# A change to a kernel

A Trainium2 kernel in Tile. Each change is traced through the code before it is run; then its result is given, and at the end why.

## The inputs

From the reference program:

~~~python
kernel_name = 'mk_conv_preact_d2_conv_nhwc128_a2a4be'
~~~

The reference program's inputs, by name, type and shape:

~~~text
x: float32 [1, 256, 256, 128]
L0_conv_ln_scale: float32 [128]
L0_conv_ln_bias: float32 [128]
L0_conv_Wq: float32 [128, 128]
L0_conv_Wk: float32 [128, 128]
L0_conv_Wv: float32 [128, 128]
L0_conv_Wb: float32 [128, 4]
L0_conv_Wg: float32 [128, 128]
L0_conv_Wo: float32 [128, 128]
L1_conv_w_in: float32 [512, 128]
L1_conv_conv_w: float32 [256, 1, 3, 3]
L1_conv_conv_b: float32 [256]
L1_conv_x_proj_w: float32 [4, 40, 256]
L1_conv_dt_w: float32 [4, 256, 8]
L1_conv_dt_b: float32 [4, 256]
L1_conv_A_logs: float32 [1024, 16]
L1_conv_Ds: float32 [1024]
L1_conv_ln_w: float32 [256]
L1_conv_ln_b: float32 [256]
L1_conv_w_out: float32 [128, 256]
~~~

## The kernel

This version passes the check below. Parts that the changes do not touch are left out, as marked.

~~~python
import math
from contextlib import ExitStack
import numpy as np
import concourse.bass as bass
import concourse.tile as tile
from concourse import mybir
from concourse._compat import with_exitstack
F32 = mybir.dt.float32
AF = mybir.ActivationFunctionType
ALU = mybir.AluOpType
AX = mybir.AxisListType
PSUM = bass.MemoryType.PSUM
ds = bass.ds
P = 128
N = 256
NT = N * N
C = 128
H, HD = 4, 32
DI = 256
NH = DI // P
DS = 16
DR = 8
KD = 4
RC = DR + DS
T = 512
BLK = 2048
NB = NT // BLK
SPB = BLK // T
EPS = 1e-5
def bcast(ap, axis, shape):
    return ap.unsqueeze(axis).to_broadcast(shape)
class Consts:
    pass
def load_consts(tc, pool, io):
    nc = tc.nc
    c = Consts()
    c.ident = pool.tile([P, P], F32, name="ident")
    nc.sync.dma_start(out=c.ident, in_=io["c_ident"])
    c.group = pool.tile([P, P], F32, name="group")
    nc.sync.dma_start(out=c.group, in_=io["c_group"])
    c.eps = pool.tile([P, 1], F32, name="eps")
    nc.vector.memset(c.eps, EPS)
    c.gn1 = pool.tile([P, 2], F32, name="gn1")
    c.gn2 = pool.tile([P, 2], F32, name="gn2")
    return c
def finish_group_stats(tc, pool, psum, c, stats, gn):
    nc = tc.nc
    mv = pool.tile([P, 2], F32, name="mv")
    nc.vector.bn_aggr(mv, stats)
    ps = psum.tile([P, 2], F32, name="gps")
    nc.tensor.matmul(ps[:, 0:1], c.group, mv[:, 0:1], start=True, stop=True)
    nc.vector.tensor_copy(gn[:, 0:1], ps[:, 0:1])
    d = pool.tile([P, 1], F32, name="d")
    nc.vector.tensor_tensor(d, mv[:, 0:1], gn[:, 0:1], ALU.subtract)
    t = pool.tile([P, 1], F32, name="t")
    nc.vector.scalar_tensor_tensor(t, d, d, mv[:, 1:2], ALU.mult, ALU.add)
    ps2 = psum.tile([P, 2], F32, name="gps")
    nc.tensor.matmul(ps2[:, 0:1], c.group, t, start=True, stop=True)
    sd = pool.tile([P, 1], F32, name="sd")
    nc.scalar.activation(sd, ps2[:, 0:1], AF.Sqrt, bias=c.eps)
    nc.vector.reciprocal(gn[:, 1:2], sd)
def group_stats(tc, io, c):
    nc = tc.nc
    x = io["x"].rearrange("b h w c -> (b h w) c")
    with tc.tile_pool(name="a_sb", bufs=3) as sb, tc.tile_pool(name="a_st", bufs=1) as one, tc.tile_pool(
        name="a_ps", bufs=3, space=PSUM
    ) as psum, tc.tile_pool(name="a_ps1", bufs=1, space=PSUM) as psum1:
        stats = one.tile([P, NT // T, 6], F32, name="stats")
        for b in range(NB):
            xb = sb.tile([P, BLK // P, C], F32, name="xb")
            nc.sync.dma_start(out=xb, in_=x[b * BLK : (b + 1) * BLK, :].rearrange("(j p) c -> p j c", p=P))
            xt = sb.tile([P, BLK], F32, name="xt")
            for s in range(SPB):
                ps = psum.tile([P, T], F32, name="ps")
# ... lines 75 to 80 left out
def pair_norm(tc, io, c):
    nc = tc.nc
    with tc.tile_pool(name="b_w", bufs=1) as wp, tc.tile_pool(name="b_io", bufs=3) as iop, tc.tile_pool(
        name="b_sb", bufs=3
    ) as sb, tc.tile_pool(name="b_cen", bufs=4, space=PSUM) as pcen, tc.tile_pool(
        name="b_ps", bufs=2, space=PSUM
    ) as psum:
        center = wp.tile([P, P], F32, name="center")
        nc.sync.dma_start(out=center, in_=io["c_center"])
        mean = wp.tile([P, P], F32, name="mean")
        nc.sync.dma_start(out=mean, in_=io["c_mean"])
        wb = wp.tile([P, H], F32, name="wb")
        nc.sync.dma_start(out=wb, in_=io["Wb"])
        lns = wp.tile([P, 2], F32, name="lns")
# ... lines 95 to 97 left out
        off = psum.tile([P, T], F32, name="var")
        nc.tensor.matmul(off[:, 0:1], center, c.gn1[:, 0:1], start=True, stop=True)
        cb = wp.tile([P, 1], F32, name="cb")
        nc.vector.tensor_scalar(cb, off[:, 0:1], -1.0, None, ALU.mult)
        n = NT // T
        xts, zns, bis, cens, sqs, rss, cs = {}, {}, {}, {}, {}, {}, {}
        def load(b):
            if b < NB:
                xts[b] = iop.tile([P, BLK], F32, name="xt")
                nc.sync.dma_start(out=xts[b], in_=io["xT"][:, b * BLK : (b + 1) * BLK])
        def part(i):
            return i // SPB, slice(i % SPB * T, (i % SPB + 1) * T)
        def centered(i):
            b, cs = part(i)
            if i % SPB == 0:
                load(b + 2)
            cens[i] = pcen.tile([P, T], F32, name="cen")
            nc.tensor.matmul(cens[i], center, xts[b][:, cs], start=True, stop=True)
            sqs[i] = sb.tile([P, T], F32, name="sq")
            nc.scalar.activation(sqs[i], cens[i], AF.Square, bias=cb)
        def deviation(i):
            var = psum.tile([P, T], F32, name="var")
            nc.tensor.matmul(var, mean, sqs.pop(i), start=True, stop=True)
            rs = rss[i] = sb.tile([P, T], F32, name="rs")
            nc.scalar.activation(rs, var, AF.Ln, bias=c.eps)
            nc.scalar.activation(rs, rs, AF.Exp, scale=-0.5)
        def scaled(i):
            b, cs = part(i)
            if i % SPB == 0:
                zns[b] = iop.tile([P, BLK], F32, name="zn")
                bis[b] = iop.tile([H, BLK], F32, name="bi")
            zr = sb.tile([P, T], F32, name="zr")
            nc.vector.scalar_tensor_tensor(zr, cens.pop(i), cb, rss.pop(i), ALU.add, ALU.mult)
            nc.gpsimd.tensor_scalar(zns[b][:, cs], zr, lns[:, 0:1], lns[:, 1:2], ALU.mult, ALU.add)
        def biased(i):
            b, cs = part(i)
            pb = psum.tile([P, T], F32, name="pb")
            nc.tensor.matmul(pb[0:H, :], wb, zns[b][:, cs], start=True, stop=True)
            nc.vector.tensor_copy(bis[b][:, cs], pb[0:H, :])
            if i % SPB == SPB - 1:
                nc.sync.dma_start(out=io["znT"][:, b * BLK : (b + 1) * BLK], in_=zns.pop(b))
                nc.sync.dma_start(out=io["bias"][:, b * BLK : (b + 1) * BLK], in_=bis.pop(b))
        with tc.manual_schedule():
            load(0)
            load(1)
            for i in range(n + 3):
                for ahead, step in enumerate((centered, deviation, scaled, biased)):
                    if 0 <= i - ahead < n:
                        step(i - ahead)
                if i == 0:
                    nc.scalar.preload_act_table_set("natural_log_exp_and_others")
def attention(tc, io, c):
    nc = tc.nc
    NJ = N // P
    GB = 4
    RB = BLK // N
    with tc.tile_pool(name="c_w", bufs=1) as wp, tc.tile_pool(name="c_io", bufs=2) as iop, tc.tile_pool(
        name="c_sb", bufs=2
    ) as sb, tc.tile_pool(name="c_a", bufs=4) as ap, tc.tile_pool(
        name="c_pj", bufs=1, space=PSUM
    ) as pj, tc.tile_pool(name="c_sc", bufs=2, space=PSUM) as pscore, tc.tile_pool(
        name="c_tp", bufs=2, space=PSUM
    ) as ptr, tc.tile_pool(name="c_o", bufs=1, space=PSUM) as po:
        w = {}
        for name in ("Wq", "Wk", "Wv", "Wg", "Wo"):
            w[name] = wp.tile([P, P], F32, name=name)
            nc.sync.dma_start(out=w[name], in_=io[name])
        bias = wp.tile([P, NJ, H, N], F32, name="bias")
        for jt in range(NJ):
            for h in range(H):
                nc.sync.dma_start(
                    out=bias[:, jt, h, :],
                    in_=io["bias"][h].rearrange("(t j k) -> t j k", t=NJ, k=N)[jt],
                )
        with tc.For_i(0, NB // GB, 1, name="rows") as it:
            zts, xts, gates, x1s, sts, qkvs, ats, gos, ans = {}, {}, {}, {}, {}, {}, {}, {}, {}
            def block(g):
                zts[g] = iop.tile([P, BLK], F32, name="zt")
                nc.sync.dma_start(out=zts[g], in_=io["znT"][:, ds(it * (GB * BLK) + g * BLK, BLK)])
                xts[g] = iop.tile([P, BLK], F32, name="xt")
                nc.sync.dma_start(out=xts[g], in_=io["xT"][:, ds(it * (GB * BLK) + g * BLK, BLK)])
                gates[g] = iop.tile([P, BLK], F32, name="gate")
                for s in range(SPB):
                    cs = slice(s * T, (s + 1) * T)
                    pg = pj.tile([P, T], F32, name="pj")
                    nc.tensor.matmul(pg, w["Wg"], zts[g][:, cs], start=True, stop=True)
                    nc.scalar.activation(gates[g][:, cs], pg, AF.Sigmoid)
                x1s[g] = iop.tile([P, BLK], F32, name="x1")
                sts[g] = iop.tile([P, SPB, 6], F32, name="st")
            def project(g, s):
                zt = zts[g]
                cs = slice(s * T, (s + 1) * T)
                pq = pj.tile([P, T], F32, name="pj")
                nc.tensor.matmul(pq, w["Wq"], zt[:, cs], start=True, stop=True)
                qs = sb.tile([P, T], F32, name="qs")
                nc.scalar.activation(qs, pq, AF.Copy, scale=1.0 / math.sqrt(HD))
                pk = pj.tile([P, T], F32, name="pj")
                nc.tensor.matmul(pk, w["Wk"], zt[:, cs], start=True, stop=True)
                kt = sb.tile([P, T], F32, name="kt")
                nc.vector.tensor_copy(kt, pk)
                pv = pj.tile([P, T // P, P], F32, name="pj")
                for m in range(T // P):
                    nc.tensor.matmul(
                        pv[:, m, :], zt[:, s * T + m * P : s * T + (m + 1) * P], w["Wv"], start=True, stop=True
                    )
                v = sb.tile([P, T // P, P], F32, name="v")
                nc.vector.tensor_copy(v, pv)
                qkvs[g, s] = qs, kt, v
            def scores(g, s, r):
                qs, kt, _ = qkvs[g, s]
                sc = [ap.tile([P, H, N], F32, name="sc") for _ in range(NJ)]
                nm = [ap.tile([P, H], F32, name="nm") for _ in range(NJ)]
                for hh in range(H // 2):
                    ps = pscore.tile([P, 2, T], F32, name="ps")
                    for jt in range(NJ):
                        for e in range(2):
                            hs = slice((hh * 2 + e) * HD, (hh * 2 + e + 1) * HD)
                            nc.tensor.matmul(
                                ps[:, e, jt * N : (jt + 1) * N],
                                qs[hs, r * N + jt * P : r * N + (jt + 1) * P],
                                kt[hs, r * N : (r + 1) * N],
                                start=True,
                                stop=True,
                            )
                    for e in range(2):
                        h = hh * 2 + e
                        for jt in range(NJ):
                            nc.vector.tensor_tensor_reduce(
                                sc[jt][:, h, :],
                                ps[:, e, jt * N : (jt + 1) * N],
                                bias[:, jt, h, :],
                                -1.0,
                                3.0e38,
                                ALU.add,
                                ALU.min,
                                nm[jt][:, h : h + 1],
                            )
                ans[g, s, r] = []
                for jt in range(NJ):
                    ex = ap.tile([P, H, N], F32, name="ex")
                    sm = ap.tile([P, H], F32, name="sm")
                    for h in range(H):
                        nc.scalar.activation(
                            ex[:, h, :],
                            sc[jt][:, h, :],
                            AF.Exp,
                            scale=-1.0,
                            bias=nm[jt][:, h : h + 1],
                            accum_out=sm[:, h : h + 1],
                        )
                    rs = ap.tile([P, H], F32, name="rs")
                    nc.vector.reciprocal(rs, sm)
                    an = ap.tile([P, H, N], F32, name="an")
                    nc.gpsimd.tensor_tensor(an, ex, bcast(rs, 2, [P, H, N]), ALU.mult)
                    ans[g, s, r].append(an)
            def turn(g, s, r):
                at = sb.tile([P, H, NJ, N], F32, name="at")
                for jt, an in enumerate(ans.pop((g, s, r))):
                    for hh in range(H // 2):
                        tp = ptr.tile([P, 2, NJ, P], F32, name="tp")
                        for h in range(2):
                            for k in range(NJ):
                                nc.tensor.transpose(
                                    tp[:, h, k, :], an[:, hh * 2 + h, k * P : (k + 1) * P], c.ident
                                )
                        to = at[:, hh * 2 : hh * 2 + 2, :, jt * P : (jt + 1) * P]
                        if hh:
                            nc.vector.tensor_copy(to, tp)
                        else:
                            nc.scalar.copy(to, tp)
                return at
            def values(at, go, g, s, r):
                v = qkvs[g, s][2]
                pso = po.tile([P, N], F32, name="pso")
                for h in range(H):
                    hs = slice(h * HD, (h + 1) * HD)
                    for k in range(NJ):
                        nc.tensor.matmul(
                            pso[hs, :], v[:, r * NJ + k, hs], at[:, h, k, :], start=(k == 0), stop=(k == NJ - 1)
                        )
                g0 = s * T + r * N
                nc.vector.tensor_tensor(go[:, r * N : (r + 1) * N], pso, gates[g][:, g0 : g0 + N], ALU.mult)
            def residual(go, g, s):
                cs = slice(s * T, (s + 1) * T)
                pw = pj.tile([P, T], F32, name="pj")
                nc.tensor.matmul(pw, w["Wo"], go, start=True, stop=True)
                nc.vector.tensor_tensor(x1s[g][:, cs], pw, xts[g][:, cs], ALU.add)
                nc.vector.bn_stats(sts[g][:, s, :], x1s[g][:, cs])
            rows = [(g, s, r) for g in range(GB) for s in range(SPB) for r in range(T // N)]
            def begin(g, s, r):
                if s == 0 and r == 0:
                    block(g)
                if r == 0:
                    project(g, s)
                scores(g, s, r)
            begin(*rows[0])
            for n, (g, s, r) in enumerate(rows):
                if n + 1 < len(rows):
                    begin(*rows[n + 1])
                if r == 0:
                    gos[g, s] = sb.tile([P, T], F32, name="go")
                at = turn(g, s, r)
                values(at, gos[g, s], g, s, r)
                if r == T // N - 1:
                    residual(gos.pop((g, s)), g, s)
                    if s == SPB - 1:
                        nc.sync.dma_start(out=io["x1T"][:, ds(it * (GB * BLK) + g * BLK, BLK)], in_=x1s[g])
                        nc.sync.dma_start(
                            out=io["stats2"][:, ds(it * (GB * SPB * 6) + g * SPB * 6, SPB * 6)],
                            in_=sts[g].rearrange("p a b -> p (a b)"),
                        )
    with tc.tile_pool(name="c_st", bufs=1) as one, tc.tile_pool(name="c_ps", bufs=1, space=PSUM) as psum1:
        stats = one.tile([P, NT // T * 6], F32, name="stats")
        nc.sync.dma_start(out=stats, in_=io["stats2"])
        finish_group_stats(tc, one, psum1, c, stats, c.gn2)
def conv(tc, io, c):
    nc = tc.nc
    R = 8
    RT = R * N
    QJ = T // P
    corners = (0, 2, 6, 8)
    others = (1, 3, 4, 5, 7)
    with tc.tile_pool(name="d_w", bufs=1) as wp, tc.tile_pool(name="d_in", bufs=2) as inp, tc.tile_pool(
        name="d_sb", bufs=2
    ) as sb, tc.tile_pool(name="d_out", bufs=2) as op, tc.tile_pool(name="d_ps", bufs=3, space=PSUM) as psum, tc.tile_pool(
        name="d_pd", bufs=1, space=PSUM
    ) as pdp:
        win = wp.tile([P, DI], F32, name="win")
        nc.sync.dma_start(out=win, in_=io["w_inT"][:, 0:DI])
        w4 = wp.tile([P, 4, DI], F32, name="w4")
# ... lines 328 to 330 left out
        cw = wp.tile([P, 9, NH], F32, name="cw")
        nc.sync.dma_start(out=cw, in_=io["conv_wT"].rearrange("t (h p) -> p t h", p=P))
        cb = wp.tile([P, NH], F32, name="cb")
        nc.sync.dma_start(out=cb, in_=io["conv_b"].rearrange("(h p) -> p h", p=P))
        xpc = wp.tile([P, NH, KD * RC], F32, name="xpc")
        nc.sync.dma_start(out=xpc, in_=io["x_proj_c"].rearrange("(h p) r -> p h r", p=P))
        xpb = wp.tile([P, NH, KD * DS], F32, name="xpb")
        nc.sync.dma_start(out=xpb, in_=io["x_proj_b"].rearrange("(h p) r -> p h r", p=P))
        dsk = wp.tile([P, KD, DI], F32, name="dsk")
        nc.sync.dma_start(out=dsk.rearrange("p k d -> p (k d)"), in_=io["Ds"].partition_broadcast(P))
        sk = wp.tile([P, DI], F32, name="sk")
        nc.vector.tensor_reduce(sk, dsk.rearrange("p k d -> p d k"), AX.X, ALU.add)
        for b in range(N // R):
# ... lines 344 to 346 left out
            raw = inp.tile([P, R + 2, N], F32, name="raw")
# ... lines 348 to 351 left out
            pad = inp.tile([P, R + 2, N + 2], F32, name="pad")
# ... lines 353 to 367 left out
            xi = inp.tile([P, NH, R + 2, N + 2], F32, name="xi")
            nc.gpsimd.memset(xi[:, :, :, 0:1], 0.0)
            nc.gpsimd.memset(xi[:, :, :, N + 1 : N + 2], 0.0)
            for r in range(0, R + 2, rr):
                for h in range(NH):
                    rows = min(rr, R + 2 - r)
                    pi = psum.tile([P, T], F32, name="ps").rearrange("p (r w) -> p r w", w=N)[:, 0:rows, :]
# ... lines 375 to 378 left out
            xk = op.tile([P, RT // P, DI], F32, name="xk")
            y0 = op.tile([P, RT // P, DI], F32, name="y0")
            bk = op.tile([P, KD, RT // P, DS], F32, name="bk")
            dc = op.tile([P, RT], F32, name="dc")
            for q in range(RT // T):
                qs = slice(q * QJ, (q + 1) * QJ)
                xc = sb.tile([P, NH, T], F32, name="xc")
                for h in range(NH):
                    ps = psum.tile([P, T], F32, name="ps")
# ... lines 388 to 396 left out
                    acc = sb.tile([P, T], F32, name="acc")
# ... lines 398 to 407 left out
                    sg = sb.tile([P, T], F32, name="sg")
                    nc.scalar.activation(sg, acc, AF.Sigmoid, bias=cb[:, h : h + 1])
                    nc.vector.scalar_tensor_tensor(xc[:, h, :], acc, cb[:, h : h + 1], sg, ALU.add, ALU.mult)
                pd = pdp.tile([P, T], F32, name="pd")
# ... lines 412 to 416 left out
                pb = pdp.tile([P, QJ, KD * DS], F32, name="pb")
# ... lines 418 to 423 left out
                pt = pdp.tile([P, QJ, DI], F32, name="pt")
# ... lines 425 to 435 left out
def swap(tc, io, src, dst):
    nc = tc.nc
    B = 128
    Q = 16
    PR = KD // 2 * RC
    s = io[src].rearrange("p (i h w) -> i p h w", h=B, w=N)
    d = io[dst].rearrange("p (w i h) -> i p w h", i=N // B, h=B)
    with tc.tile_pool(name=f"s_{dst}", bufs=1) as sb:
        for j in range(N // B):
            a = sb.tile([P, B, B], F32, name="a")
# ... lines 446 to 451 left out
            o = sb.tile([P, B, B], F32, name="o")
            for n, q in enumerate(range(0, B, Q)):
# ... lines 454 to 458 left out
                for i in range(N // B):
                    nc.scalar.dma_start(
                        out=d[i, :, j * B + q : j * B + q + Q, :], in_=o[i * PR : (i + 1) * PR, q : q + Q, :]
                    )
def turned(nc, c, out, in_, start, stop):
    nc.tensor.matmul(out, in_, c.ident, is_transpose=True, start=start, stop=stop, skip_group_check=True)
def scans(tc, io, c):
    nc = tc.nc
    TB = 1024
    NJ = TB // P
    LAG = 3
    HS = 6
    DA = 6
    LOOP = 18 if N == 256 else 6
    PB = T // DI
    with tc.tile_pool(name="e_w", bufs=1) as wp, tc.tile_pool(name="e_1", bufs=1) as sb1, tc.tile_pool(
        name="e_2", bufs=2
    ) as sb2, tc.tile_pool(name="e_ps", bufs=1, space=PSUM) as psum:
        dtw = wp.tile([P, KD, DI], F32, name="dtw")
        nc.sync.dma_start(out=dtw[0:DR], in_=io["dt_wT"])
        nc.sync.dma_start(out=dtw[DR : DR + 1].rearrange("o k d -> o (k d)"), in_=io["dt_b"].rearrange("(o k) d -> o (k d)", o=1))
        A = wp.tile([P, KD * NH, DS], F32, name="A")
# ... lines 481 to 483 left out
        state = wp.tile([P, DS, NH], F32, name="state")
        def ring(name, n, shape, pool=wp):
            return [pool.tile(shape, F32, name=f"{name}{i}") for i in range(n)]
        DJ = NJ // 2
# ... lines 488 to 502 left out
        def mm():
            count[0] += 1
            return mms[count[0] % 2]
        class Scan:
            def __init__(self, x, k):
                self.x, self.k = x, k
                self.across = k % 2 == 1
                self.back = k >= 2
                rows = io["dcT" if self.across else "dc0"][self.back * RC : (self.back + 1) * RC, :]
                self.dt, self.C = rows[0:DR], rows[DR:RC]
        class Block:
            def __init__(self, S, b, it=0):
                self.S, self.b, self.it = S, b, it
                self.n = S.x * (NT // TB) + b
                self.delta, self.dxt, self.bt = (r[b % 2] for r in (deltas, dxts, bts))
                self.y, self.xk, self.dt = ybs[0], xks[0], dts[0]
                self.pieces = None
                self.free, self.started = set(), set()
            def where(self, unit=1):
                n = TB // unit
                if self.S.back:
                    return ds((NT - TB * (self.b + 1)) // unit - self.it * (LOOP * n), n)
                return ds(self.b * n + self.it * (LOOP * n), n)
            def rows(self, of):
                if not self.S.across:
                    return of[self.where(), :].rearrange("(j p) c -> p j c", p=P)
                of = of.rearrange("(g p w) c -> p g w c", p=P, w=N)
                return of[:, :, self.where(N), :].rearrange("p g w c -> p g (w c)")
            def slot(self, j):
                G, W = N // P, TB // N
                return (j % G) * W + j // G if self.S.across else j
            def as_rows(self, tile):
                return tile.rearrange("p (g w) c -> p g (w c)", g=N // P) if self.S.across else tile
            def in_order(self, tile, i, n):
                G, W = N // P, TB // N
                if self.S.across:
                    return tile.rearrange("p (g w) c -> p w g c", g=G)[:, i * W // n : (i + 1) * W // n]
                return tile[:, i * NJ // n : (i + 1) * NJ // n, :].rearrange("p (w g) c -> p w g c", g=G)
            def load(self):
                nc.sync.dma_start(out=self.dt[0:DR, :], in_=self.S.dt[:, self.where()])
            def load_tokens(self):
                nc.sync.dma_start(out=self.as_rows(self.bt), in_=self.rows(io["bk"][self.S.k]))
                nc.sync.dma_start(out=self.as_rows(self.xk), in_=self.rows(io["xk"]))
            def advance(self, now, after):
                if self.pieces is None:
                    self.pieces = begin(self)
                while self.pieces and self.pieces[0][:2] <= (now, after):
                    _, _, f, *args = self.pieces.pop(0)
                    f(*args)
        def begin(B):
            k = B.S.k
            B.pu, B.e = {}, None
            def rate(h):
                if B.e is None:
                    B.e = sb1.tile([P, NH, TB], F32, name="e")
                pu = B.pu[h] = mm()
                for q in range(0, TB, T):
                    nc.tensor.matmul(
                        pu[:, q : q + T],
                        dtw[0 : DR + 1, k, h * P : (h + 1) * P],
                        B.dt[0 : DR + 1, q : q + T],
                        start=True,
                        stop=True,
                    )
            def size(h):
                nc.scalar.activation(B.e[:, h, :], B.pu[h], AF.Abs)
            def exp():
                nc.scalar.activation(B.e, B.e, AF.Exp, scale=-1.0)
            def log():
                B.lw = sb1.tile([P, NH, TB], F32, name="lw")
                nc.scalar.activation(B.lw, B.e, AF.Ln, bias=1.0)
            def one_plus():
                B.w = sb1.tile([P, NH, TB], F32, name="w")
                nc.scalar.activation(B.w, B.e, AF.Identity, bias=1.0)
            def rest():
                nc.scalar.activation(B.w, B.w, AF.Identity, scale=-1.0, bias=1.0)
            def less(h):
                nc.gpsimd.tensor_tensor(B.lw[:, h, :], B.lw[:, h, :], B.w[:, h, :], ALU.add)
            def log1p(h):
                nc.gpsimd.tensor_tensor(B.lw[:, h, :], B.lw[:, h, :], B.e[:, h, :], ALU.add)
            def softplus(h):
                nc.vector.scalar_tensor_tensor(B.delta[:, h, :], B.pu[h], 0.0, B.lw[:, h, :], ALU.max, ALU.add)
            def turn_rate(i):
                B.pt = mm().rearrange("p (j d) -> p j d", d=DI)
                for j in range(NJ // 2):
                    for h in range(NH):
                        at = (i * NJ // 2 + j) * P
                        nc.tensor.transpose(B.pt[:, j, h * P : (h + 1) * P], B.delta[:, h, at : at + P], c.ident)
            def times_x(i):
                G = N // P
                nc.vector.tensor_tensor(
                    B.dxt[:, i * NJ // 2 : (i + 1) * NJ // 2, :].rearrange("p (w g) c -> p w g c", g=G),
                    B.pt.rearrange("p (w g) c -> p w g c", g=G),
                    B.in_order(B.xk, i, 2),
                    ALU.mult,
                )
# ... lines 599 to 620 left out
        def fetch(B, m):
            nc.sync.dma_start(out=ccs[m % 4], in_=B.S.C[m : m + 1, B.where()].partition_broadcast(P))
        def scale(B, m, h):
            dg, bu = dgs[m % 4], bus[m % 4]
            for j in range(h * DJ // 2, (h + 1) * DJ // 2):
                nc.scalar.activation(dg[:, j, :], c.ident, AF.Copy, scale=B.bt[:, B.slot(j), m : m + 1])
                at = B.slot(DJ + j)
                nc.scalar.activation(bu[:, j, :], B.dxt[:, DJ + j, :], AF.Copy, scale=B.bt[:, at, m : m + 1])
        def decay(B, m, h):
            da = das[((B.n * DS + m) * NH + h) % DA]
            nc.scalar.activation(da, B.delta[:, h, :], AF.Exp, scale=A[:, B.S.k * NH + h, m : m + 1])
        def turn(B, m, h):
            d1 = B.d1 = mm()
            dg, bu = dgs[m % 4], bus[m % 4]
            hc = slice(h * P, (h + 1) * P)
            for j in range(DJ):
                nc.tensor.matmul(d1[:, j * P : (j + 1) * P], B.dxt[:, j, hc], dg[:, j, :], start=True, stop=True)
            for j in range(DJ, NJ):
                nc.tensor.transpose(d1[:, j * P : (j + 1) * P], bu[:, j - DJ, hc], c.ident)
            d1s.append(d1)
        d1s = []
        def recur(B, m, h):
            hs = hss[(B.n * DS + m) % HS]
            o, d0, d1 = hs[:, h, :], das[((B.n * DS + m) * NH + h) % DA], d1s.pop(0)
            if B.S.back:
                o, d0, d1 = o[:, ::-1], d0[:, ::-1], d1[:, ::-1]
            nc.vector.tensor_tensor_scan(o, d0, d1, state[:, m, h : h + 1], ALU.mult, ALU.add)
            last = 0 if B.S.back else TB - 1
            nc.vector.tensor_copy(state[:, m, h : h + 1], hs[:, h, last : last + 1])
            nc.gpsimd.tensor_tensor(hs[:, h, :], hs[:, h, :], ccs[m % 4], ALU.mult)
        waiting = []
        def collect(B, m, h, j):
            g, r = divmod(B.slot(j), PB)
            first = m == 0 and h == 0 and g not in B.started
            turned(
                nc,
                c,
                pys[g][:, r, h * P : (h + 1) * P],
                hss[(B.n * DS + m) % HS][:, h, j * P : (j + 1) * P],
                first,
                m == DS - 1,
            )
            B.started.add(g)
        def collect_some(most):
            for x in list(waiting):
                if most == 0:
                    break
                B, _, _, j = x
                if B.slot(j) // PB in B.free:
                    waiting.remove(x)
                    collect(*x)
                    most -= 1
        def evict(B, after, part):
            n = NJ // PB // 2
            for g in range(part * n, (part + 1) * n):
                to = B.y[:, g * PB : (g + 1) * PB, :]
                nc.vector.tensor_tensor(to, to, pys[g], ALU.add)
                if after:
                    after.free.add(g)
            if part == 1:
                nc.sync.dma_start(out=B.rows(io["y"]), in_=B.as_rows(B.y))
        U = NH * DS
        share = {6: 0, 7: 8, 8: 0, 18: 3, 20: 3, 22: 5, 24: 5}
        def body(blocks, before, after):
            own = len(blocks)
            at_hand = dict(enumerate(blocks + after))
            if before:
                at_hand[-1] = before
                before.free = before.started = set(range(NJ // PB))
                d1s[:] = [mms[count[0] % 2]]
            def at(u):
                x, s = divmod(u, U)
                return (at_hand[x], *divmod(s, NH)) if x in at_hand else None
            def do(f, u):
                if at(u):
                    f(*at(u))
# ... lines 697 to 709 left out
            for x, B in enumerate(blocks):
                nxt = at_hand.get(x + 1)
                for s in range(U):
# ... lines 713 to 724 left out
                    if at(u - LAG * NH):
                        waiting.extend((*at(u - LAG * NH), j) for j in range(NJ))
                    collect_some(len(waiting) if s == LAG * NH - 1 else share.get(s, 10))
                    if x - 1 in at_hand and s in (6, 8):
                        evict(at_hand[x - 1], B, (s - 6) // 2)
# ... lines 730 to 737 left out
            if not after:
                waiting.extend((*at(u), j) for u in range(own * U - LAG * NH, own * U) for j in range(NJ))
                collect_some(len(waiting))
                for part in range(2):
                    evict(blocks[-1], None, part)
            assert not waiting
        n = NT // TB
        passes = (n - 2) // LOOP
        first = (n - passes * LOOP) // 4 * 2
        order = [Scan(x, k) for x, k in enumerate((0, 2, 1, 3))]
        for x, S in enumerate(order):
# ... lines 749 to 765 left out
def output(tc, io, c):
    nc = tc.nc
    out = io["out"].rearrange("b h w c -> (b h w) c")
    TB = 1024
    NJ = TB // P
    QJ = T // P
    with tc.tile_pool(name="f_w", bufs=1) as wp, tc.tile_pool(name="f_in", bufs=3) as inp, tc.tile_pool(
        name="f_sb", bufs=2
    ) as sb, tc.tile_pool(name="f_ps", bufs=2, space=PSUM) as psum, tc.tile_pool(
        name="f_po", bufs=1, space=PSUM
    ) as po:
        wz = wp.tile([P, DI], F32, name="wz")
        nc.sync.dma_start(out=wz, in_=io["w_inT"][:, DI : 2 * DI])
        wo = wp.tile([P, NH, C], F32, name="wo")
        nc.sync.dma_start(out=wo, in_=io["w_outT"].rearrange("(h p) c -> p h c", p=P))
        ln = wp.tile([P, 2, NH], F32, name="ln")
        nc.sync.dma_start(out=ln[:, 0, :], in_=io["ln_w"].rearrange("(h p) -> p h", p=P))
        nc.sync.dma_start(out=ln[:, 1, :], in_=io["ln_b"].rearrange("(h p) -> p h", p=P))
        for b in range(NT // TB):
            cols = slice(b * TB, (b + 1) * TB)
            xt = inp.tile([P, TB], F32, name="xt")
            nc.sync.dma_start(out=xt, in_=io["x1T"][:, cols])
            y = inp.tile([P, NJ, DI], F32, name="y")
            nc.sync.dma_start(out=y, in_=io["y"][cols, :].rearrange("(j p) c -> p j c", p=P))
            xn = sb.tile([P, TB], F32, name="xn")
            nc.vector.tensor_scalar(xn, xt, c.gn2[:, 0:1], c.gn2[:, 1:2], ALU.subtract, ALU.mult)
            st = sb.tile([P, NJ, 6], F32, name="st")
            mv = sb.tile([P, NJ, 2], F32, name="mv")
# ... lines 794 to 796 left out
            sd = sb.tile([P, NJ], F32, name="sd")
            nc.scalar.activation(sd, mv[:, :, 1], AF.Sqrt, bias=c.eps)
            rs = sb.tile([P, NJ], F32, name="rs")
# ... lines 800 to 802 left out
            ot = sb.tile([P, NJ, C], F32, name="ot")
            for s in range(TB // T):
                cs = slice(s * T, (s + 1) * T)
                yz = sb.tile([P, NH, T], F32, name="yz")
                z = sb.tile([P, NH, T], F32, name="z")
                for h in range(NH):
                    pz = psum.tile([P, T], F32, name="pz")
                    nc.tensor.matmul(pz, wz[:, h * P : (h + 1) * P], xn[:, cs], start=True, stop=True)
                    nc.scalar.activation(z[:, h, :], pz, AF.Silu)
                    pt = psum.tile([P, QJ, P], F32, name="pt")
# ... lines 813 to 818 left out
                pw = po.tile([P, T], F32, name="pw")
                for h in range(NH):
                    nc.tensor.matmul(pw, wo[:, h, :], yz[:, h, :], start=(h == 0), stop=(h == NH - 1))
                r = sb.tile([P, T], F32, name="r")
                nc.vector.tensor_tensor(r, pw, xt[:, cs], ALU.add)
                pr = po.tile([P, QJ, C], F32, name="pr")
# ... lines 825 to 828 left out
SCRATCH = {
# ... lines 830 to 842 left out
def build(ctx: ExitStack, tc: tile.TileContext, io):
    const = ctx.enter_context(tc.tile_pool(name="const", bufs=1))
    c = load_consts(tc, const, io)
    group_stats(tc, io, c)
    pair_norm(tc, io, c)
    attention(tc, io, c)
    conv(tc, io, c)
    swap(tc, io, "dc1", "dcT")
    scans(tc, io, c)
    output(tc, io, c)
def shape_constants():
    f = np.float32
    eye = np.eye(P, dtype=f)
    return {
        "c_ident": eye,
        "c_group": np.kron(np.eye(32, dtype=f), np.full((4, 4), 0.25, f)),
        "c_center": eye - np.full((P, P), 1.0 / P, f),
        "c_mean": np.full((P, P), 1.0 / P, f),
    }
# ... lines 862 to 875 left out
def kernel(**inputs):
# ... lines 877 to 879 left out
    arrays, io = {}, {}
    for name, a in {**layout({k: np.asarray(v) for k, v in inputs.items()}), **shape_constants()}.items():
        arrays[f"in_{name}"] = a
        io[name] = nc.dram_tensor(f"in_{name}", a.shape, mybir.dt.from_np(a.dtype), kind="ExternalInput").ap()
    for name, shape in SCRATCH.items():
        io[name] = nc.dram_tensor(f"mid_{name}", shape, F32, kind="Internal").ap()
    io["out"] = nc.dram_tensor("out_0", (1, N, N, C), F32, kind="ExternalOutput").ap()
# ... lines 887 to 891 left out
~~~

## The check

Each version is built for the chip and then run in the instruction-level simulator with its race detector on. The run must end, and the outputs must be finite and agree with the reference within bounds. A version can fail by a data race, a semaphore race, a deadlock, NaN or inf, wrong values, a read of memory that it has not written, or a refusal by the build. The simulator fills memory that was never written with NaN and refuses most reads of bytes that still belong to an earlier tile. Tile gives a tile its slot at its first write; tiles of one tag take their slots in the order in which the code first writes them, while other ready work may be reordered; a deadlock over slots is found when the kernel is built.

## Change 1, to the kernel above

~~~diff
--- before.py
+++ after.py
@@ -149,15 +149,20 @@
 def attention(tc, io, c):
     nc = tc.nc
     NJ = N // P
-    GB = 4
-    RB = BLK // N
+    GB = min(NB, 32)
+    RB = T // N
+    LEAD = 3
+    UR = H // 2
+    UC = RB * UR
+    UB = SPB * UC
+    U = GB * UB
     with tc.tile_pool(name="c_w", bufs=1) as wp, tc.tile_pool(name="c_io", bufs=2) as iop, tc.tile_pool(
-        name="c_sb", bufs=2
-    ) as sb, tc.tile_pool(name="c_a", bufs=4) as ap, tc.tile_pool(
-        name="c_pj", bufs=1, space=PSUM
+        name="c_in", bufs=3
+    ) as inp, tc.tile_pool(name="c_sb", bufs=2) as sb, tc.tile_pool(name="c_a", bufs=3) as ap, tc.tile_pool(
+        name="c_pj", bufs=2, space=PSUM
     ) as pj, tc.tile_pool(name="c_sc", bufs=2, space=PSUM) as pscore, tc.tile_pool(
         name="c_tp", bufs=2, space=PSUM
-    ) as ptr, tc.tile_pool(name="c_o", bufs=1, space=PSUM) as po:
+    ) as ptr:
         w = {}
         for name in ("Wq", "Wk", "Wv", "Wg", "Wo"):
             w[name] = wp.tile([P, P], F32, name=name)
@@ -169,143 +174,197 @@
                     out=bias[:, jt, h, :],
                     in_=io["bias"][h].rearrange("(t j k) -> t j k", t=NJ, k=N)[jt],
                 )
-        with tc.For_i(0, NB // GB, 1, name="rows") as it:
-            zts, xts, gates, x1s, sts, qkvs, ats, gos, ans = {}, {}, {}, {}, {}, {}, {}, {}, {}
-            def block(g):
-                zts[g] = iop.tile([P, BLK], F32, name="zt")
-                nc.sync.dma_start(out=zts[g], in_=io["znT"][:, ds(it * (GB * BLK) + g * BLK, BLK)])
-                xts[g] = iop.tile([P, BLK], F32, name="xt")
-                nc.sync.dma_start(out=xts[g], in_=io["xT"][:, ds(it * (GB * BLK) + g * BLK, BLK)])
-                gates[g] = iop.tile([P, BLK], F32, name="gate")
-                for s in range(SPB):
-                    cs = slice(s * T, (s + 1) * T)
-                    pg = pj.tile([P, T], F32, name="pj")
-                    nc.tensor.matmul(pg, w["Wg"], zts[g][:, cs], start=True, stop=True)
-                    nc.scalar.activation(gates[g][:, cs], pg, AF.Sigmoid)
-                x1s[g] = iop.tile([P, BLK], F32, name="x1")
-                sts[g] = iop.tile([P, SPB, 6], F32, name="st")
-            def project(g, s):
-                zt = zts[g]
-                cs = slice(s * T, (s + 1) * T)
+        with tc.For_i(0, NB // GB, 1, name="rows") as it, tc.manual_schedule():
+            zts, xts, gates, x1s, sts, gos, ats = {}, {}, {}, {}, {}, {}, {}
+            qs, kts, vs = {}, {}, {}
+            pss, scs, nms, exs, sms, ans = {}, {}, {}, {}, {}, {}
+            def load(g):
+                if g < GB:
+                    zts[g] = inp.tile([P, BLK], F32, name="zt")
+                    nc.sync.dma_start(out=zts[g], in_=io["znT"][:, ds(it * (GB * BLK) + g * BLK, BLK)])
+                    xts[g] = inp.tile([P, BLK], F32, name="xt")
+                    nc.sync.dma_start(out=xts[g], in_=io["xT"][:, ds(it * (GB * BLK) + g * BLK, BLK)])
+            def chunk(k):
+                g, s = divmod(k, SPB)
+                return g, s, slice(s * T, (s + 1) * T)
+            def query(k):
+                g, s, cs = chunk(k)
                 pq = pj.tile([P, T], F32, name="pj")
-                nc.tensor.matmul(pq, w["Wq"], zt[:, cs], start=True, stop=True)
-                qs = sb.tile([P, T], F32, name="qs")
-                nc.scalar.activation(qs, pq, AF.Copy, scale=1.0 / math.sqrt(HD))
+                nc.tensor.matmul(pq, w["Wq"], zts[g][:, cs], start=True, stop=True)
+                def out():
+                    qs[k] = sb.tile([P, T], F32, name="qs")
+                    nc.scalar.activation(qs[k], pq, AF.Copy, scale=1.0 / math.sqrt(HD))
+                return out
+            def key(k):
+                g, s, cs = chunk(k)
                 pk = pj.tile([P, T], F32, name="pj")
-                nc.tensor.matmul(pk, w["Wk"], zt[:, cs], start=True, stop=True)
-                kt = sb.tile([P, T], F32, name="kt")
-                nc.vector.tensor_copy(kt, pk)
-                pv = pj.tile([P, T // P, P], F32, name="pj")
+                nc.tensor.matmul(pk, w["Wk"], zts[g][:, cs], start=True, stop=True)
+                def out():
+                    kts[k] = sb.tile([P, T], F32, name="kt")
+                    nc.vector.tensor_copy(kts[k], pk)
+                return out
+            def value(k):
+                g, s, cs = chunk(k)
+                pv = pj.tile([P, T], F32, name="pj").rearrange("p (m c) -> p m c", c=P)
                 for m in range(T // P):
                     nc.tensor.matmul(
-                        pv[:, m, :], zt[:, s * T + m * P : s * T + (m + 1) * P], w["Wv"], start=True, stop=True
+                        pv[:, m, :], zts[g][:, s * T + m * P : s * T + (m + 1) * P], w["Wv"], start=True, stop=True
                     )
-                v = sb.tile([P, T // P, P], F32, name="v")
-                nc.vector.tensor_copy(v, pv)
-                qkvs[g, s] = qs, kt, v
-            def scores(g, s, r):
-                qs, kt, _ = qkvs[g, s]
-                sc = [ap.tile([P, H, N], F32, name="sc") for _ in range(NJ)]
-                nm = [ap.tile([P, H], F32, name="nm") for _ in range(NJ)]
-                for hh in range(H // 2):
-                    ps = pscore.tile([P, 2, T], F32, name="ps")
-                    for jt in range(NJ):
-                        for e in range(2):
-                            hs = slice((hh * 2 + e) * HD, (hh * 2 + e + 1) * HD)
-                            nc.tensor.matmul(
-                                ps[:, e, jt * N : (jt + 1) * N],
-                                qs[hs, r * N + jt * P : r * N + (jt + 1) * P],
-                                kt[hs, r * N : (r + 1) * N],
-                                start=True,
-                                stop=True,
-                            )
-                    for e in range(2):
-                        h = hh * 2 + e
-                        for jt in range(NJ):
-                            nc.vector.tensor_tensor_reduce(
-                                sc[jt][:, h, :],
-                                ps[:, e, jt * N : (jt + 1) * N],
-                                bias[:, jt, h, :],
-                                -1.0,
-                                3.0e38,
-                                ALU.add,
-                                ALU.min,
-                                nm[jt][:, h : h + 1],
-                            )
-                ans[g, s, r] = []
-                for jt in range(NJ):
-                    ex = ap.tile([P, H, N], F32, name="ex")
-                    sm = ap.tile([P, H], F32, name="sm")
+                def out():
+                    vs[k] = sb.tile([P, T // P, P], F32, name="v")
+                    nc.vector.tensor_copy(vs[k], pv)
+                return out
+            def gate(k):
+                g, s, cs = chunk(k)
+                if s == 0:
+                    gates[g] = iop.tile([P, BLK], F32, name="gate")
+                pg = pj.tile([P, T], F32, name="pj")
+                nc.tensor.matmul(pg, w["Wg"], zts[g][:, cs], start=True, stop=True)
+                return lambda: nc.scalar.copy(gates[g][:, cs], pg)
+            def weighted(row):
+                k, r = divmod(row, RB)
+                g, s, _ = chunk(k)
+                at = ats.pop(row)
+                pso = pj.tile([P, T], F32, name="pj")
+                for i in range(NJ):
                     for h in range(H):
-                        nc.scalar.activation(
-                            ex[:, h, :],
-                            sc[jt][:, h, :],
-                            AF.Exp,
-                            scale=-1.0,
-                            bias=nm[jt][:, h : h + 1],
-                            accum_out=sm[:, h : h + 1],
+                        hs = slice(h * HD, (h + 1) * HD)
+                        nc.tensor.matmul(
+                            pso[hs, 0:N], vs[k][:, r * NJ + i, hs], at[:, h, i, :], start=(i == 0), stop=(i == NJ - 1)
                         )
-                    rs = ap.tile([P, H], F32, name="rs")
-                    nc.vector.reciprocal(rs, sm)
-                    an = ap.tile([P, H, N], F32, name="an")
-                    nc.gpsimd.tensor_tensor(an, ex, bcast(rs, 2, [P, H, N]), ALU.mult)
-                    ans[g, s, r].append(an)
-            def turn(g, s, r):
-                at = sb.tile([P, H, NJ, N], F32, name="at")
-                for jt, an in enumerate(ans.pop((g, s, r))):
-                    for hh in range(H // 2):
-                        tp = ptr.tile([P, 2, NJ, P], F32, name="tp")
-                        for h in range(2):
-                            for k in range(NJ):
-                                nc.tensor.transpose(
-                                    tp[:, h, k, :], an[:, hh * 2 + h, k * P : (k + 1) * P], c.ident
-                                )
-                        to = at[:, hh * 2 : hh * 2 + 2, :, jt * P : (jt + 1) * P]
-                        if hh:
-                            nc.vector.tensor_copy(to, tp)
-                        else:
-                            nc.scalar.copy(to, tp)
-                return at
-            def values(at, go, g, s, r):
-                v = qkvs[g, s][2]
-                pso = po.tile([P, N], F32, name="pso")
-                for h in range(H):
-                    hs = slice(h * HD, (h + 1) * HD)
-                    for k in range(NJ):
-                        nc.tensor.matmul(
-                            pso[hs, :], v[:, r * NJ + k, hs], at[:, h, k, :], start=(k == 0), stop=(k == NJ - 1)
-                        )
-                g0 = s * T + r * N
-                nc.vector.tensor_tensor(go[:, r * N : (r + 1) * N], pso, gates[g][:, g0 : g0 + N], ALU.mult)
-            def residual(go, g, s):
-                cs = slice(s * T, (s + 1) * T)
+                def out():
+                    if r == 0:
+                        gos[k] = sb.tile([P, T], F32, name="go")
+                    g0 = s * T + r * N
+                    nc.vector.tensor_tensor(
+                        gos[k][:, r * N : (r + 1) * N], pso[:, 0:N], gates[g][:, g0 : g0 + N], ALU.mult
+                    )
+                return out
+            def residual(k):
+                g, s, cs = chunk(k)
                 pw = pj.tile([P, T], F32, name="pj")
-                nc.tensor.matmul(pw, w["Wo"], go, start=True, stop=True)
-                nc.vector.tensor_tensor(x1s[g][:, cs], pw, xts[g][:, cs], ALU.add)
-                nc.vector.bn_stats(sts[g][:, s, :], x1s[g][:, cs])
-            rows = [(g, s, r) for g in range(GB) for s in range(SPB) for r in range(T // N)]
-            def begin(g, s, r):
-                if s == 0 and r == 0:
-                    block(g)
-                if r == 0:
-                    project(g, s)
-                scores(g, s, r)
-            begin(*rows[0])
-            for n, (g, s, r) in enumerate(rows):
-                if n + 1 < len(rows):
-                    begin(*rows[n + 1])
-                if r == 0:
-                    gos[g, s] = sb.tile([P, T], F32, name="go")
-                at = turn(g, s, r)
-                values(at, gos[g, s], g, s, r)
-                if r == T // N - 1:
-                    residual(gos.pop((g, s)), g, s)
+                nc.tensor.matmul(pw, w["Wo"], gos.pop(k), start=True, stop=True)
+                def out():
+                    if s == 0:
+                        x1s[g] = iop.tile([P, BLK], F32, name="x1")
+                        sts[g] = iop.tile([P, SPB, 6], F32, name="st")
+                    nc.vector.tensor_tensor(x1s[g][:, cs], pw, xts[g][:, cs], ALU.add)
+                    nc.vector.bn_stats(sts[g][:, s, :], x1s[g][:, cs])
                     if s == SPB - 1:
                         nc.sync.dma_start(out=io["x1T"][:, ds(it * (GB * BLK) + g * BLK, BLK)], in_=x1s[g])
                         nc.sync.dma_start(
                             out=io["stats2"][:, ds(it * (GB * SPB * 6) + g * SPB * 6, SPB * 6)],
                             in_=sts[g].rearrange("p a b -> p (a b)"),
                         )
+                return out
+            def scores(u):
+                row, hh = divmod(u, UR)
+                k, r = divmod(row, RB)
+                ps = pss[u] = pscore.tile([P, 2, T], F32, name="ps")
+                for jt in range(NJ):
+                    for e in range(2):
+                        hs = slice((hh * 2 + e) * HD, (hh * 2 + e + 1) * HD)
+                        nc.tensor.matmul(
+                            ps[:, e, jt * N : (jt + 1) * N],
+                            qs[k][hs, r * N + jt * P : r * N + (jt + 1) * P],
+                            kts[k][hs, r * N : (r + 1) * N],
+                            start=True,
+                            stop=True,
+                        )
+            def biased(u):
+                ps = pss.pop(u)
+                scs[u] = ap.tile([P, 2, NJ, N], F32, name="sc")
+                nms[u] = ap.tile([P, 2, NJ], F32, name="nm")
+                for e in range(2):
+                    for jt in range(NJ):
+                        nc.vector.tensor_tensor_reduce(
+                            scs[u][:, e, jt, :],
+                            ps[:, e, jt * N : (jt + 1) * N],
+                            bias[:, jt, u % UR * 2 + e, :],
+                            -1.0,
+                            3.0e38,
+                            ALU.add,
+                            ALU.min,
+                            nms[u][:, e, jt : jt + 1],
+                        )
+            def exponentials(u):
+                exs[u] = ap.tile([P, 2 * NJ, N], F32, name="ex")
+                sms[u] = ap.tile([P, 2 * NJ], F32, name="sm")
+                for e in range(2):
+                    for jt in range(NJ):
+                        x = e * NJ + jt
+                        nc.scalar.activation(
+                            exs[u][:, x, :],
+                            scs[u][:, e, jt, :],
+                            AF.Exp,
+                            scale=-1.0,
+                            bias=nms[u][:, e, jt : jt + 1],
+                            accum_out=sms[u][:, x : x + 1],
+                        )
+            def normalized(u):
+                rs = ap.tile([P, 2 * NJ], F32, name="rs")
+                nc.vector.reciprocal(rs, sms.pop(u))
+                ans[u] = ap.tile([P, 2 * NJ, N], F32, name="an")
+                nc.gpsimd.tensor_tensor(ans[u], exs.pop(u), bcast(rs, 2, [P, 2 * NJ, N]), ALU.mult)
+            def turned(u, e):
+                row, hh = divmod(u, UR)
+                if row not in ats:
+                    ats[row] = sb.tile([P, H, NJ, N], F32, name="at")
+                tp = ptr.tile([P, T], F32, name="tp").rearrange("p (i q) -> p i q", q=T // NJ)[:, :, 0:N]
+                for i in range(NJ):
+                    for jt in range(NJ):
+                        nc.tensor.transpose(
+                            tp[:, i, jt * P : (jt + 1) * P],
+                            ans[u][:, e * NJ + jt, i * P : (i + 1) * P],
+                            c.ident,
+                        )
+                to = ats[row][:, hh * 2 + e, :, :]
+                if e:
+                    nc.vector.tensor_copy(to, tp)
+                else:
+                    nc.scalar.copy(to, tp)
+            def piece(make, n, limit):
+                return make(n) if 0 <= n < limit else lambda: None
+            K = GB * SPB
+            load(0)
+            load(1)
+            for u in range(3 - 2 * UC, U + 2):
+                k, i = divmod(u, UC)
+                here, soon, later = 0 <= u < U, 0 <= u + 2 < U, 0 <= u + LEAD < U
+                if 0 <= u + 1 < U:
+                    normalized(u + 1)
+                if here:
+                    turned(u, 0)
+                if i == 0:
+                    piece(key, k + 1, K)()
+                elif i == 2:
+                    piece(value, k + 1, K)()
+                elif i == 3:
+                    piece(query, k + 2, K)()
+                if here:
+                    turned(u, 1)
+                if later:
+                    scores(u + LEAD)
+                outs = []
+                if u % UR == 0 and u > 0:
+                    outs.append(piece(weighted, u // UR - 1, K * RB))
+                if i == 1:
+                    outs.append(piece(residual, k - 1, K))
+                elif i == 3 and here:
+                    outs.append(piece(gate, k + SPB, K))
+                if later:
+                    biased(u + LEAD)
+                if soon:
+                    exponentials(u + 2)
+                for out in outs:
+                    out()
+                if -SPB <= u < 0:
+                    gate(u + SPB)()
+                if u % UB == 1 and here:
+                    g = u // UB
+                    nc.scalar.activation(gates[g], gates[g], AF.Sigmoid)
+                if u % UB == 2:
+                    load(u // UB + 2)
     with tc.tile_pool(name="c_st", bufs=1) as one, tc.tile_pool(name="c_ps", bufs=1, space=PSUM) as psum1:
         stats = one.tile([P, NT // T * 6], F32, name="stats")
         nc.sync.dma_start(out=stats, in_=io["stats2"])
~~~

### Trace

1. Hunks.
- Hunk 1: `GB`=32, `RB`=2, `LEAD`=3, `UR`=2, `UC`=4, `UB`=16, `U`=512; `K`=128 comes in hunk 2. New pool `c_in` (3 bufs); `c_a` 4→3; `c_pj` 1→2; `c_o` removed.
- Hunk 2: the body goes under `tc.manual_schedule()`. `zt` and `xt` move to `inp`. `query`, `key`, `value`, `gate`, `weighted` and `residual` share tag `pj`, with evacuation deferred. `sc`, `nm`, `ex`, `sm`, `an` hold a head pair per unit `u`. `tp` is [P,512]. Sigmoid runs once per block, in place. The loop runs `u` from -5 to 513.

2. PSUM: `pj` 2×1 bank, `ps` 2×2 banks, `tp` 2×1 bank, 8 in total. The Trainium skill, PSUM — Partial Sum Buffer, gives 8 banks per partition, so it fits exactly.

3. SBUF per partition: weights 2.5 KiB, bias 8; `c_io` gate 16, x1 16, st small; `c_in` 2×3×8=48; `c_sb` qs, kt, v, go 4×4=16, at 16; `c_a` sc, ex, an 3×3×4=36; constants about 1. Roughly 160 KiB, far below about 208.

4. Prologue. Does every name exist before it is read?
- u=-5 (k=-2, i=3): `query(0)`; reads `zts[0]`, loaded first.
- u=-4 (k=-1, i=0): `key(0)`; `later` false; `gate(0)` creates `gates[0]`.
- u=-3 (i=1): `scores(0)` reads `qs[0]`, `kts[0]`; `residual(-2)` is a no-op; `biased(0)`; `gate(1)`.
- u=-2 (i=2): `value(0)`, `scores(1)`, `exponentials(0)`, `gate(2)`. `u % UB == 2`: -2 % 16 = 14, no load.
- u=-1 (i=3): `normalized(0)`, `query(1)`, `scores(2)`; `here` false so no piece gate; `gate(3)`.
- u=0: `turned(0,·)` reads `ans[0]`; `key(1)`; `scores(3)` (row 1, chunk 0).
- u=1: `scores(4)` needs `qs[1]` (u=-1) and `kts[1]` (u=0). Sigmoid on `gates[0]`, all four chunks written.
- u=2: `value(1)`, `weighted(0)` reads `vs[0]` and the gate after Sigmoid; `load(2)`.
Every read follows its write.

5. Slots of `qs` (2). `query(k+2)` writes at u=4k+3 and needs `qs[k]` released. The last scores of chunk k, unit 4k+3, issue at u=4k. `key(k+1)` at u=4k needs `kts[k-1]`, last read at u=4k-4. Both waits point backwards.

6. Slots of `v` (2). `value(k+1)` at u=4k+2 needs `vs[k-1]`. Its last row 2k-1 is weighted when u//2-1=2k-1, at u=4k, two trips earlier. `vs[k]` itself, written at 4k-2, serves u=4k+2 and 4k+4.

7. Slots of `at` and `go` (2 each). Row R is written at u=2R and 2R+1 and read at u=2R+2, after `turned` opens R+1 in that trip: two live. R+2 opens at 2R+4. `gos[k]` is written at 4k+2 and 4k+4, read by `residual(k)` at u=4k+5; `gos[k+1]` opens at 4k+6.

8. Slots of `pj` (2). Can deferred evacuation hold three tiles? Per trip: i=0 key (evacuated at once), weighted; i=1 residual; i=2 value, weighted; i=3 query, gate. Only one deferred tile exists per trip and `for out in outs: out()` empties it before the next trip. At most two are live.

9. Slots of `c_a` (3) and `ps` (2). `sc[u+3]` is written before `exponentials(u+2)` reads `sc[u+2]`; it replaces `sc[u]`, read at trip u-2. `ex[u+2]` replaces `ex[u-1]`, also read at trip u-2. `an[u+1]` replaces `an[u-2]`, last transposed at trip u-2. `ps` is written and read in one trip. The dicts `scs`, `nms`, `ans` are never popped, but a release depends on accessors, not on Python references.

10. Slots of `gate` (2). `gate(k+4)` at u=4k+3; for k=4g it opens `gates[g+1]` at u=16g+3 and needs `gates[g-1]`. Its last row 8g-1 is weighted at u=16g, earlier. The chunks of g+1 are written at 16g+3, +7, +11, +15; Sigmoid for g+1 comes at 16g+17; the first read, row 8g+8, at 16g+18. Sigmoid runs once per block, g=31 at u=497. The in-place form on ScalarE follows the copies through Tile's dependency tracking.

11. Slots of `zt`, `xt` (3). `load(g+2)` at u=16g+2 needs block g-1 released. `xts[g-1]` is last read by `residual(4g-1)` at u=16g+1, just before. `zts[g-1]` is last read by `value(4g-1)` at u=16g-6. The first read of `zts[g+2]` is `gate(4g+8)` at u=16g+19. `zts[1]` is first read at u=3, after `load(1)`. `x1s[g]` opens at 16g+5, stored at 16g+17; two slots suffice.

12. Epilogue. The range ends at u=513. u=508: `scores(511)`. u=509: `exponentials(511)`. u=510: `normalized(511)`. u=511: `turned(511,·)`; `gate(131)` is cut by `K`. u=512: `weighted(255)`, 255<256; `key(129)` cut. u=513: k=128, i=1, `residual(127)` with s=3 stores block 31. `load(32)` at u=482 is stopped by `g < GB`.

13. Accumulation in `weighted`. The order is now i outer, h inner, so four groups are open in one bank. Does `start=(i == 0)` of head 1 clear head 0's bits? Heads write partitions 0-31, 32-63, 64-95, 96-127. The Trainium skill, PSUM — Partial Sum Buffer, states that a first matmul clears only the quadrants it writes and that groups in different quadrants of a bank are independent. All four use row tile 0 with K=128, so they are column tiles, which may share a bank. The sums hold on the hardware rule. A check on interleaved groups is conceivable, since `skip_group_check=True` appears in scans, but there the groups share quadrants; here `hs` keeps them disjoint. Only `pso[:, 0:N]` is read, the written half.

14. Score banks: `ps[:, e, …]` puts row tile `hs` of each e in its own bank. Units with another `hh` take another tile or wait for release.

15. Layout. `ex` index x = e·2+jt holds queries jt on partitions, keys free; bias head `u % UR * 2 + e` equals hh·2+e. `tp` view is [P,2,256], `q=T // NJ`=256=N. `tp[:, i, jt*P:]` is the transpose of key block i for query tile jt, so `at[:, h, i, :]` is [key, query 256], as `weighted` needs with `vs[k][:, r*NJ+i, hs]`. All four transposes fill the bank; one engine alone reads each `tp` tile. `bcast(rs, 2, [P,4,N])` matches `ex`; GpSimd touches SBUF only. The inner `turned` shadows the module function only inside `attention`.

16. `For_i(0, 1, 1)` makes one trip; offsets reach 31·2048+2048=65536 and 31·24+24=768, the full `x1T` and `stats2`. How the builder treats `manual_schedule` inside the loop, the Trainium skill does not say.

17. No printed line gives a missing write, slot cycle or wrong index. The riskiest new access is the interleaved accumulation in `pso`, closed by `hs = slice(h * HD, (h + 1) * HD)`; next is `load(u // UB + 2)`, closed by `residual` one trip earlier. The remaining risk is a builder refusal. The forecast is a pass.

Verdict before the run: it passes the check (chance of passing: 80 in 100).

### Result

The version passed the check. It also gave the right result on a Trainium2 chip.

## Why change 1 passed

A near version failed with a data race:

~~~text
PsumBankConflict: PSUM bank conflict (core 0): PE WRITE(ps_3348) and the earlier PE WRITE(ps_3348) both use PSUM bank 2, partitions 0-31, and nothing orders them: the earlier instruction is PE instruction #903 and engine PE is only synchronized with PE instructions through #901. PSUM collision: two Tensor Engine matmuls from different row tiles (stationary operands at SBUF partitions 0 and 64, tiling mode 32x128) write the same PSUM bank quadrant (partitions 0-127 and 0-127) without ordering. The PE array runs different row tiles of one tiling mode concurrently; on trn2 this is NRT error 1004 (PSUM_COLLISION) at 4 or more fp32 columns per matmul and silently wrong sums at 1-2 columns.
[cut]
~~~

From that version to this one (the hunks that bear on the fault; 4 others are left out):

~~~diff
--- before.py
+++ after.py
@@ -258,58 +259,66 @@
                 return out
             def scores(u):
-                row, jt = divmod(u, NJ)
+                row, hh = divmod(u, UR)
                 k, r = divmod(row, RB)
                 ps = pss[u] = pscore.tile([P, 2, T], F32, name="ps")
-                for h in range(H):
-                    hs = slice(h * HD, (h + 1) * HD)
-                    nc.tensor.matmul(
-                        ps[:, h % 2, h // 2 * N : (h // 2 + 1) * N],
-                        qs[k][hs, r * N + jt * P : r * N + (jt + 1) * P],
-                        kts[k][hs, r * N : (r + 1) * N],
-                        start=True,
-                        stop=True,
-                    )
+                for jt in range(NJ):
+                    for e in range(2):
+                        hs = slice((hh * 2 + e) * HD, (hh * 2 + e + 1) * HD)
+                        nc.tensor.matmul(
+                            ps[:, e, jt * N : (jt + 1) * N],
+                            qs[k][hs, r * N + jt * P : r * N + (jt + 1) * P],
+                            kts[k][hs, r * N : (r + 1) * N],
+                            start=True,
+                            stop=True,
+                        )
             def biased(u):
                 ps = pss.pop(u)
-                scs[u] = ap.tile([P, H, N], F32, name="sc")
-                nms[u] = ap.tile([P, H], F32, name="nm")
-                for h in range(H):
-                    nc.vector.tensor_tensor_reduce(
-                        scs[u][:, h, :],
-                        ps[:, h % 2, h // 2 * N : (h // 2 + 1) * N],
-                        bias[:, u % NJ, h, :],
-                        -1.0,
-                        3.0e38,
-                        ALU.add,
-                        ALU.min,
-                        nms[u][:, h : h + 1],
-                    )
+                scs[u] = ap.tile([P, 2, NJ, N], F32, name="sc")
+                nms[u] = ap.tile([P, 2, NJ], F32, name="nm")
+                for e in range(2):
+                    for jt in range(NJ):
+                        nc.vector.tensor_tensor_reduce(
+                            scs[u][:, e, jt, :],
+                            ps[:, e, jt * N : (jt + 1) * N],
+                            bias[:, jt, u % UR * 2 + e, :],
+                            -1.0,
+                            3.0e38,
+                            ALU.add,
+                            ALU.min,
+                            nms[u][:, e, jt : jt + 1],
+                        )
             def exponentials(u):
-                exs[u] = ap.tile([P, H, N], F32, name="ex")
-                sms[u] = ap.tile([P, H], F32, name="sm")
-                for h in range(H):
-                    nc.scalar.activation(
-                        exs[u][:, h, :],
-                        scs[u][:, h, :],
-                        AF.Exp,
-                        scale=-1.0,
-                        bias=nms[u][:, h : h + 1],
-                        accum_out=sms[u][:, h : h + 1],
-                    )
+                exs[u] = ap.tile([P, 2 * NJ, N], F32, name="ex")
+                sms[u] = ap.tile([P, 2 * NJ], F32, name="sm")
+                for e in range(2):
+                    for jt in range(NJ):
+                        x = e * NJ + jt
+                        nc.scalar.activation(
+                            exs[u][:, x, :],
+                            scs[u][:, e, jt, :],
+                            AF.Exp,
+                            scale=-1.0,
+                            bias=nms[u][:, e, jt : jt + 1],
+                            accum_out=sms[u][:, x : x + 1],
+                        )
             def normalized(u):
-                rs = ap.tile([P, H], F32, name="rs")
+                rs = ap.tile([P, 2 * NJ], F32, name="rs")
                 nc.vector.reciprocal(rs, sms.pop(u))
-                ans[u] = ap.tile([P, H, N], F32, name="an")
-                nc.gpsimd.tensor_tensor(ans[u], exs.pop(u), bcast(rs, 2, [P, H, N]), ALU.mult)
-            def turned(u, hh):
-                row, jt = divmod(u, NJ)
+                ans[u] = ap.tile([P, 2 * NJ, N], F32, name="an")
+                nc.gpsimd.tensor_tensor(ans[u], exs.pop(u), bcast(rs, 2, [P, 2 * NJ, N]), ALU.mult)
+            def turned(u, e):
+                row, hh = divmod(u, UR)
                 if row not in ats:
                     ats[row] = sb.tile([P, H, NJ, N], F32, name="at")
-                tp = ptr.tile([P, 2, NJ, P], F32, name="tp")
-                for h in range(2):
-                    for i in range(NJ):
-                        nc.tensor.transpose(tp[:, h, i, :], ans[u][:, hh * 2 + h, i * P : (i + 1) * P], c.ident)
-                to = ats[row][:, hh * 2 : hh * 2 + 2, :, jt * P : (jt + 1) * P]
-                if hh:
+                tp = ptr.tile([P, T], F32, name="tp").rearrange("p (i q) -> p i q", q=T // NJ)[:, :, 0:N]
+                for i in range(NJ):
+                    for jt in range(NJ):
+                        nc.tensor.transpose(
+                            tp[:, i, jt * P : (jt + 1) * P],
+                            ans[u][:, e * NJ + jt, i * P : (i + 1) * P],
+                            c.ident,
+                        )
+                to = ats[row][:, hh * 2 + e, :, :]
+                if e:
                     nc.vector.tensor_copy(to, tp)
                 else:
~~~

The fragile place is `scores`. Each head's matmul contracts over 32 partitions, `qs[k][hs, …]`, so heads 0 to 3 are row tiles at partitions 0, 32, 64 and 96, and each writes all 128 output partitions. `ps` is [P, 2, 512] fp32, two banks, selected by its second index.

The Trainium skill, PSUM — Partial Sum Buffer, states the deciding rule: two TensorE writes from different row tiles of one tiling mode into one bank and quadrant collide unless software orders them. The message agrees, naming error 1004.

The near version wrote `ps[:, h % 2, h // 2 * N : (h // 2 + 1) * N]`. Heads 0 and 2 both land in the first bank, in different columns. The message names stationary operands at partitions 0 and 64 in one tile, `ps_3348`, which are those two heads. Heads 1 and 3 share the second bank the same way; no message shows that pair.

This version makes the unit a head pair, `row, hh = divmod(u, UR)`, and writes `ps[:, e, jt * N : (jt + 1) * N]`. `hs` depends on `hh` and `e` but not on `jt`, so both writes into bank `e` come from one row tile. The kernel before the change used the same indexing. The chip run also gave the right result.

The trace in hindsight. Step 14 decided it: `ps[:, e, …]` gives each row tile its own bank. Step 17 ranked the interleaved accumulation in `pso` and `load(u // UB + 2)` as riskiest and left out the score banks, where the near version failed.

The result settles two doubts: the check accepts the four interleaved groups of step 13, and the builder accepts `tc.manual_schedule()` inside `For_i` from step 16. Step 16's extents, 65536 and 768, match `NT` and `NT // T * 6`, but the shapes of `x1T` and `stats2` in `SCRATCH` are left out.

To carry over. When a change regroups matmuls that contract over 32-partition slices into a multi-bank PSUM tile, list for each bank the start partitions of the operands that write it. Two different start partitions of one tiling mode in one bank and quadrant, with nothing ordering them, collide even in disjoint columns.
